# A change to a kernel

A Trainium2 kernel in Tile for eight cores. Each change is traced through the code before it is run; then its result is given, and at the end why.

## The inputs

From the reference program:

~~~python
kernel_name = 'mk_macaron_d2_jaxref_r4_6ea76e'
~~~

The reference program's inputs, by name, type and shape, before any split over the cores:

~~~text
L0_attn_x: bfloat16 [8, 1024, 256]
L0_attn_w_qkv: bfloat16 [256, 768]
L0_attn_w_out: bfloat16 [256, 256]
L0_attn_b_out: bfloat16 [256]
L0_ffn_Wr: bfloat16 [256, 8]
L0_ffn_br: bfloat16 [8]
L0_ffn_W_up: bfloat16 [4, 256, 682]
L0_ffn_b_up: bfloat16 [4, 682]
L0_ffn_W_down: bfloat16 [8, 682, 256]
L0_ffn_b_down: bfloat16 [8, 256]
L1_attn_ln_gamma: bfloat16 [256]
L1_attn_ln_beta: bfloat16 [256]
L1_attn_in_proj_w: bfloat16 [1024, 256]
L1_attn_conv_w: bfloat16 [512, 1, 4]
L1_attn_conv_b: bfloat16 [512]
L1_attn_x_proj_w: bfloat16 [96, 512]
L1_attn_dt_proj_w: bfloat16 [512, 64]
L1_attn_dt_proj_b: bfloat16 [512]
L1_attn_A_log: bfloat16 [512, 16]
L1_attn_D: bfloat16 [512]
L1_attn_out_proj_w: bfloat16 [256, 512]
L1_ffn_W_r: bfloat16 [256, 256]
L1_ffn_W_k: bfloat16 [256, 256]
L1_ffn_W_v: bfloat16 [256, 256]
L1_ffn_mu_r: bfloat16 [256]
L1_ffn_mu_k: bfloat16 [256]
~~~

## The kernel

This version passes the check below.

~~~python
import concourse.bass as bass
from concourse import mybir
from concourse.masks import make_identity
from concourse.kernels.custom_comms.mesh import tile_mesh_allgather_device, tile_mesh_alltoall_device
F = mybir.dt.float32
B = mybir.dt.bfloat16
ALU = mybir.AluOpType
ACT = mybir.ActivationFunctionType
AX = mybir.AxisListType
GROUPS = [list(range(8))]
NT, D, E, FF = 8, 256, 8, 682
BIG = 3.0e38
LIMIT = 3600.0
FT, BT = 52.0, 24.0
KF = [128, 128, 128, 128, 128, 42]
def input_shard_spec():
    return {"L0_attn_x": (("core_a", "core_b", "hbm"), None, None)}
def run(gen):
    for _ in gen:
        pass
class Stream:
    def __init__(self, gen, total):
        self.gen, self.total, self.t, self.done = gen, total, 0.0, False
    def step(self):
        try:
            self.t += next(self.gen)
        except StopIteration:
            self.done = True
def weave(*streams, until=None):
    while True:
        live = [s for s in streams if not s.done]
        if not live or (until is not None and until.done):
            return
        min(live, key=lambda s: s.t / s.total).step()
class K:
    def __init__(self, tc, ins, outs, pools):
        self.tc, self.nc, self.ins, self.outs = tc, tc.nc, ins, outs
        self.cp, self.wp, self.ps, self.dp = pools
    def const(self, shape, dt, name):
        return self.cp.tile(shape, dt, name=name, tag=name)
    def work(self, shape, dt, tag, bufs=2):
        return self.wp.tile(shape, dt, name=tag, tag=tag, bufs=bufs)
    def pconst(self, shape, dt, name):
        return self.pp.tile(shape, dt, name=name, tag=name, bufs=1)
    def pwork(self, shape, dt, tag, bufs=2):
        return self.pp.tile(shape, dt, name=tag, tag=tag, bufs=bufs)
    def mm(self, shape=(128, 512), dt=F, tag="mm"):
        return self.ps.tile(list(shape), dt, name=tag, tag=tag, bufs=2)
    def ring(self, pool, *tags, bufs=1):
        n = [0]
        def alloc(shape=(128, 512), dt=F):
            n[0] += 1
            t = tags[n[0] % len(tags)]
            return pool.tile(list(shape), dt, name=t, tag=t, bufs=bufs)
        return alloc
    def setup(self):
        nc, ins = self.nc, self.ins
        c, pc = self.const, self.pconst
        self.xin = [pc([128, 4, D], B, f"xin{h}") for h in range(2)]
        x = ins["L0_attn_x"]
        for h in range(2):
            nc.sync.dma_start(self.xin[h][:], x[0, 512 * h:512 * h + 512].rearrange("(t p) d -> p t d", p=128))
        self.Wr = c([128, 2, E], B, "Wr")
        nc.sync.dma_start(self.Wr[:], ins["L0_ffn_Wr"].rearrange("(k p) e -> p k e", p=128))
        self.br = c([128, E], B, "br")
        nc.sync.dma_start(self.br[:], ins["L0_ffn_br"][:].unsqueeze(0).to_broadcast([128, E]))
        self.mhalf = c([128, 4], F, "mhalf")
        nc.gpsimd.memset(self.mhalf[:], -0.5)
        self.ident = c([128, 128], B, "ident")
        make_identity(nc, self.ident[:])
        self.ones = c([128, 128], B, "ones")
        nc.gpsimd.memset(self.ones[:], 1.0)
        self.stage = c([128, 128], B, "stage")
        nc.gpsimd.memset(self.stage[:], 0.0)
        bu = ins["L0_ffn_b_up"]
        nc.sync.dma_start(self.stage[0:20, :], bu[:, 0:640].rearrange("g (f p) -> g f p", p=128))
        nc.sync.dma_start(self.stage[20:24, 0:42], bu[:, 640:682])
        self.Wup = []
        for g in range(4):
            w = c([128, 2, 768], B, f"Wup{g}")
            nc.gpsimd.memset(w[:, :, FF:768], 0.0)
            nc.sync.dma_start(w[:, :, 0:FF], ins["L0_ffn_W_up"][g].rearrange("(k p) f -> p k f", p=128))
            self.Wup.append(w)
        self.Wd = c([128, E, 6, D], B, "Wd")
        nc.gpsimd.memset(self.Wd[:, :, 5, :], 0.0)
        for e in range(E):
            nc.sync.dma_start(self.Wd[:, e, 0:5, :], ins["L0_ffn_W_down"][e, 0:640].rearrange("(f p) h -> p f h", p=128))
        nc.sync.dma_start(self.Wd[0:42, :, 5, :], ins["L0_ffn_W_down"][:, 640:682].rearrange("e p h -> p e h"))
        nc.sync.dma_start(self.Wd[42:43, :, 5, :], ins["L0_ffn_b_down"][:, :].unsqueeze(0))
        self.mid5 = []
        for g in range(4):
            t = c([128, 512], B, f"mid{g}5")
            nc.gpsimd.memset(t[:], 0.0)
            nc.gpsimd.memset(t[32:64, :], 1.0)
            self.mid5.append(t)
        self.wqkv = pc([128, 2, 768], B, "wqkv")
        nc.sync.dma_start(self.wqkv[:], ins["L0_attn_w_qkv"].rearrange("(k p) e -> p k e", p=128))
        self.vrow = {}
        r = 24
        for nm, n in (("L1_attn_ln_gamma", 2), ("L1_attn_ln_beta", 2), ("L1_attn_conv_b", 4), ("L1_attn_dt_proj_b", 4),
                      ("L1_attn_D", 4), ("L1_ffn_mu_r", 2), ("L1_ffn_mu_k", 2)):
            self.vrow[nm] = r
            r += n
    def setup_late(self):
        nc, ins = self.nc, self.ins
        c, pc = self.const, self.pconst
        self.stage2 = c([128, 128], B, "stage2")
        nc.gpsimd.memset(self.stage2[:], 0.0)
        for nm, r in self.vrow.items():
            n = ins[nm].shape[0] // 128
            nc.sync.dma_start(self.stage2[r:r + n, :], ins[nm].rearrange("(f p) -> f p", p=128))
        self.wo = pc([128, 2, D], B, "wo")
        nc.sync.dma_start(self.wo[:], ins["L0_attn_w_out"].rearrange("(k p) e -> p k e", p=128))
        self.bo = pc([1, 2, D], B, "bo")
        nc.sync.dma_start(self.bo[:], ins["L0_attn_b_out"][:].unsqueeze(0).unsqueeze(0).to_broadcast([1, 2, D]))
        self.wnat = {}
        for nm, key, nb in (("L1_ffn_W_r", "wr", 2), ("L1_ffn_W_k", "wk", 2), ("L1_ffn_W_v", "wv", 2), ("L1_attn_in_proj_w", "win", 8)):
            t = pc([128, nb, D], B, "nat_" + key)
            nc.sync.dma_start(t[:], ins[nm].rearrange("(b p) d -> p b d", p=128))
            self.wnat[key] = t
        t = pc([128, 2, 512], B, "nat_wout")
        nc.sync.dma_start(t[:], ins["L1_attn_out_proj_w"].rearrange("(b p) d -> p b d", p=128))
        self.wnat["wout"] = t
        t = pc([96, 512], B, "nat_xp")
        nc.sync.dma_start(t[:], ins["L1_attn_x_proj_w"][:, :])
        self.wnat["xp"] = t
        t = pc([128, 4, 64], B, "nat_dtp")
        nc.sync.dma_start(t[:], ins["L1_attn_dt_proj_w"].rearrange("(b p) r -> p b r", p=128))
        self.wnat["dtp"] = t
        self.alog = pc([128, 4, 16], B, "alog")
        nc.sync.dma_start(self.alog[:], ins["L1_attn_A_log"].rearrange("(b p) n -> p b n", p=128))
        self.convw = pc([128, 4, 4], B, "convw")
        nc.sync.dma_start(self.convw[:], ins["L1_attn_conv_w"].rearrange("(b p) o k -> p b (o k)", p=128))
        self.mask = pc([128, 128], B, "cmask")
        nc.gpsimd.memset(self.mask[:], BIG)
        nc.gpsimd.affine_select(self.mask[:], self.mask[:], pattern=[[1, 128]], compare_op=ALU.is_ge, fill=0.0, base=0, channel_multiplier=-1)
        self.mask2 = pc([128, 128], F, "cmask2")
        nc.gpsimd.memset(self.mask2[:], BIG)
        nc.gpsimd.affine_select(self.mask2[:], self.mask2[:], pattern=[[-1, 128]], compare_op=ALU.is_ge, fill=-BIG, base=0, channel_multiplier=1)
        self.nsel = pc([128, 4, 16], B, "nsel")
        nc.gpsimd.memset(self.nsel[:], 0.0)
        for g in range(4):
            for j in range(4):
                nc.gpsimd.memset(self.nsel[32 * j:32 * j + 32, g, 4 * g + j:4 * g + j + 1], 1.0)
    def make_grid(self):
        nc = self.nc
        self.grid = self.const([128, 6, 15], F, "grid")
        g0 = self.grid[:, 0, :]
        nc.gpsimd.iota(g0, [[1, 15]], base=1, channel_multiplier=0, allow_small_or_imprecise_dtypes=True)
        for r in range(5, -1, -1):
            nc.vector.tensor_scalar(self.grid[:, r, :], g0, 16.0 ** -(r + 1), None, ALU.mult)
    def make_vec(self):
        nc = self.nc
        p = self.mm((128, 128), B)
        nc.tensor.transpose(p[:, 0:24], self.stage[0:24, :], self.ident[0:24, 0:24])
        self.bup = self.const([128, 24], F, "bup")
        nc.vector.tensor_copy(self.bup[:], p[:, 0:24])
    def make_vec_late(self):
        nc = self.nc
        p = self.mm((128, 128), B)
        nc.tensor.transpose(p[:, 0:44], self.stage2[0:44, :], self.ident[0:44, 0:44])
        self.vec = self.const([128, 44], F, "vec")
        nc.vector.tensor_copy(self.vec[:], p[:, 0:44])
    def v(self, nm, i):
        r = self.vrow[nm] + i
        return self.vec[:, r:r + 1]
    def setup_attn(self):
        nc, c = self.nc, self.pconst
        self.wq = c([128, 2, 16, 32], B, "wq")
        self.wk = c([128, 2, 16, 32], B, "wk")
        for w, o, s in ((self.wq, 0, 0.25), (self.wk, 256, 1.0)):
            nc.gpsimd.memset(w[:], 0.0)
            for k in range(2):
                nc.vector.tensor_scalar(w[:, k, :, 0:16], self.wqkv[:, k, o:o + 256].rearrange("p (h i) -> p h i", i=16), s, None, ALU.mult)
        self.V = c([128, NT, 16, 32], B, "V")
        nc.gpsimd.memset(self.V[:, :, :, 16:32], 0.0)
        nc.gpsimd.memset(self.V[:, :, :, 16:17], 1.0)
        self.kq = {}
    def tpose(self, dst, srcs, scale=None, eng="v"):
        nc = self.nc
        p = self.mm((128, 512), B)
        off, n = 0, srcs[0].shape[1]
        for s in srcs:
            m = s.shape[0]
            nc.tensor.transpose(p[0:n, off:off + m], s, self.ident[0:m, 0:m])
            off += m
        if scale is None:
            nc.vector.tensor_copy(dst, p[0:n, 0:off])
        else:
            for d_, sc in zip(dst, scale):
                nc.vector.tensor_scalar(d_, p[0:n, 0:off], sc, None, ALU.mult)
    def setup_l1(self):
        nc, c = self.nc, self.const
        om = c([128, 4], F, "om")
        r = self.vrow["L1_ffn_mu_r"]
        nc.vector.tensor_scalar(om[:], self.vec[:, r:r + 4], -1.0, 1.0, ALU.mult, ALU.add)
        self.rk = {}
        for key, o in (("wr", 0), ("wk", 2)):
            cur, prv = c([128, 2, D], B, key + "T"), c([128, 2, D], B, key + "Tp")
            for k in range(2):
                self.tpose((cur[:, k, :], prv[:, k, :]), [self.wnat[key][:, b, 128 * k:128 * k + 128] for b in range(2)],
                           scale=(self.vec[:, r + o + k:r + o + k + 1], om[:, o + k:o + k + 1]))
                yield 1.0
            self.rk[key] = (cur, prv)
        self.wvT = c([128, 2, D], B, "wvT")
        for k in range(2):
            self.tpose((self.wvT[:, k, :],), [self.wnat["wv"][:, b, 128 * k:128 * k + 128] for b in range(2)], scale=(0.25,))
            yield 0.6
        cw = c([128, 4, 4], F, "cw")
        nc.vector.tensor_copy(cw[:], self.convw[:])
        self.WcT = []
        for tap in range(4):
            t = c([128, 2, 512], B, f"WcT{tap}")
            sc = self.pwork([128, 4, D], B, "Yexp", self.ybufs)
            for b in range(4):
                nc.gpsimd.tensor_scalar(sc[:, b, :], self.wnat["win"][:, b, :], cw[:, b, tap:tap + 1], 1.0, ALU.mult, ALU.mult)
            yield 0.5
            for k in range(2):
                self.tpose(t[:, k, :], [sc[:, b, 128 * k:128 * k + 128] for b in range(4)])
                yield 0.6
            self.WcT.append(t)
        self.WzT = c([128, 2, 512], B, "WzT")
        for k in range(2):
            self.tpose(self.WzT[:, k, :], [self.wnat["win"][:, 4 + b, 128 * k:128 * k + 128] for b in range(4)])
            yield 0.6
        self.xpT = c([128, 4, 96], B, "xpT")
        for b in range(4):
            self.tpose(self.xpT[:, b, :], [self.wnat["xp"][:, 128 * b:128 * b + 128]])
            yield 0.6
        self.dtT = c([64, 512], B, "dtT")
        self.tpose(self.dtT[:], [self.wnat["dtp"][:, b, :] for b in range(4)])
        yield 0.6
        self.woT = c([128, 4, D], B, "woT")
        for b in range(4):
            self.tpose(self.woT[:, b, :], [self.wnat["wout"][:, q, 128 * b:128 * b + 128] for q in range(2)])
            yield 0.6
        self.A = c([128, 4, 16], F, "A")
        nc.scalar.activation(self.A[:], self.alog[:], ACT.Exp)
        nc.vector.tensor_scalar(self.A[:], self.A[:], -1.0, None, ALU.mult)
        self.diagD = []
        for b in range(4):
            t = c([128, 128], B, f"diagD{b}")
            nc.vector.tensor_scalar(t[:], self.ident[:], self.v("L1_attn_D", b), None, ALU.mult)
            self.diagD.append(t)
    def stats(self, x, eps=1e-5):
        nc, n = self.nc, x.shape[1]
        mv = self.work([128, 4, 2], F, "mv", 6)
        sts = []
        for i in range(n):
            st = self.work([128, 6], F, "bnst", 4)
            nc.vector.bn_stats(st[:], x[:, i, :])
            sts.append(st)
        for i in range(n):
            nc.vector.bn_aggr(mv[:, i, :], sts[i][:])
        return mv, self.rsqrt(mv[:, 0:n, 1], eps)
    def rsqrt(self, var, eps):
        nc, n = self.nc, var.shape[1]
        ve = self.work([128, 4], F, "ve", 6)
        nc.gpsimd.tensor_scalar(ve[:, 0:n], var, 1.0, eps, ALU.mult, ALU.add)
        rs = self.work([128, 4], F, "rs", 6)
        nc.gpsimd.tensor_tensor(rs[:, 0:n], ve[:, 0:n], self.mhalf[:, 0:n], ALU.pow)
        return rs
    def normT(self, x, dst, ps, evac="v", lag=1.0):
        nc, n = self.nc, x.shape[1]
        mv, rs = self.stats(x)
        yield lag
        xn = self.work([128, 4, D], B, "xn", 3)
        for i in range(n):
            nc.vector.tensor_scalar(xn[:, i, :], x[:, i, :], mv[:, i, 0:1], rs[:, i:i + 1], ALU.subtract, ALU.mult)
        yield 1.0
        yield from self.tposeN(xn, dst, n, ps, evac)
    def tposeN(self, xn, dst, n, ps, evac="v"):
        nc = self.nc
        per = 2 if n <= 2 else 1
        for q in range(0, 2, per):
            p = ps((128, per, 128 * n), B)
            for k in range(per):
                for i in range(n):
                    nc.tensor.transpose(p[:, k, 128 * i:128 * i + 128], xn[:, i, 128 * (q + k):128 * (q + k) + 128], self.ident[:])
            if evac[q % len(evac)] == "a":
                nc.scalar.activation(dst[:, q:q + per, :], p[:], ACT.Copy)
            else:
                nc.vector.tensor_copy(dst[:, q:q + per, :], p[:])
            yield 1.0
    def scores(self, x, S, t0, xnT, ps, evac="av"):
        nc, n = self.nc, x.shape[1]
        yield from self.normT(x, xnT, ps, evac)
        p = ps((128, n, E))
        for i in range(n):
            for k in range(2):
                nc.tensor.matmul(p[:, i, :], xnT[:, k, 128 * i:128 * i + 128], self.Wr[:, k, :], start=(k == 0), stop=(k == 1))
        lg = self.work([128, n, E], F, "slog")
        nc.vector.tensor_tensor(lg[:], p[:], self.br[:].unsqueeze(1).to_broadcast([128, n, E]), ALU.add)
        yield 1.0
        m = self.work([128, n], F, "smax")
        nc.vector.tensor_reduce(m[:], lg[:], AX.X, ALU.max)
        sh = self.work([128, n, E], F, "sshift")
        nc.vector.tensor_tensor(sh[:], lg[:], m[:].unsqueeze(2).to_broadcast([128, n, E]), ALU.subtract)
        ex = self.work([128, n, E], F, "sexp")
        nc.scalar.activation(ex[:], sh[:], ACT.Exp)
        yield 1.0
        sm = self.work([128, n], F, "ssum")
        nc.vector.tensor_reduce(sm[:], ex[:], AX.X, ALU.add)
        rc = self.work([128, n], F, "srec")
        nc.vector.reciprocal(rc[:], sm[:])
        nc.vector.tensor_tensor(S[:, t0:t0 + n, :], ex[:], rc[:].unsqueeze(2).to_broadcast([128, n, E]), ALU.mult)
        yield 1.0
    def up(self, xnT, c, g, f, mid, ps):
        nc = self.nc
        p = ps()
        for k in range(2):
            nc.tensor.matmul(p[:], self.Wup[g][:, k, 128 * f:128 * f + 128], xnT[:, k, :], start=(k == 0), stop=(k == 1))
        if c == 1 and self.mid1 is not None:
            t = self.mid1[g, f]
        else:
            t = self.mid5[g] if f == 5 else self.mp.tile([128, 512], B, name=f"mid{g}{f}", tag=f"mid{g}{f}", bufs=1)
        n = KF[f]
        r = 5 * g + f if f < 5 else 20 + g
        nc.scalar.activation(t[0:n, :], p[0:n, :], ACT.Silu, bias=self.bup[0:n, r:r + 1])
        mid[c, g, f] = t
    def down_psum(self, t, g, mid, ps):
        nc = self.nc
        c, i = divmod(t, 4)
        p = ps()
        for f in range(6):
            nc.tensor.matmul(p[:], mid[c, g, f][:, 128 * i:128 * i + 128], self.Wd[:, 2 * g:2 * g + 2, f, :], start=(f == 0), stop=(f == 5))
            if f == 2:
                yield 0.8
        self.pd = p
    def Ytile(self):
        return self.pwork([128, E, D], B, "Yexp", self.ybufs)
    def down_store(self, Y, t, g, mid, ps, eng="a"):
        nc = self.nc
        yield from self.down_psum(t, g, mid, ps)
        p = self.pd
        dst = Y[:, 2 * g:2 * g + 2, :].rearrange("p e d -> p (e d)")
        if eng == "a":
            nc.scalar.activation(dst, p[:], ACT.Copy)
        else:
            nc.vector.tensor_copy(dst, p[:])
    def moe_early(self, xnT, mid, Y, ts, pu, pd):
        for g in range(5):
            for f in range(6):
                if g < 4:
                    self.up(xnT, 0, g, f, mid, pu)
                    yield 0.6
                if g > 0 and f % 2 == 1 and f // 2 < len(ts):
                    yield from self.down_store(Y[ts[f // 2]], ts[f // 2], g - 1, mid, pd)
                    yield 0.8
    def moe_up1(self, xnT, mid, pu):
        for g in range(4):
            for f in range(6):
                self.up(xnT, 1, g, f, mid, pu)
                yield 0.6
    def combine(self, t, Y, G, x, xo, ps, gated=False, engs="vvavpvap"):
        nc = self.nc
        if not gated:
            dg = self.work([128, E, 128], B, "dg", 2)
            for e in range(E):
                g = G[:, t, e:e + 1]
                if engs[e] == "p":
                    nc.gpsimd.tensor_scalar(dg[:, e, :], self.ident[:], g, 1.0, ALU.mult, ALU.mult)
                elif engs[e] == "a":
                    nc.scalar.activation(dg[:, e, :], self.ident[:], ACT.Copy, scale=g)
                else:
                    nc.vector.tensor_scalar(dg[:, e, :], self.ident[:], g, None, ALU.mult)
            yield 1.0
        p = ps((128, 256))
        for e in range(E):
            nc.tensor.matmul(p[:], self.ident[:] if gated else dg[:, e, :], Y[:, e, :], start=(e == 0), stop=(e == E - 1))
        yield 1.0
        nc.vector.tensor_tensor(xo, x, p[:], ALU.add)
    def down_gate(self, t, mid, G, x, xo, ps):
        nc = self.nc
        for g in range(4):
            yield from self.down_psum(t, g, mid, ps)
            p = self.pd
            for e in range(2):
                nc.vector.scalar_tensor_tensor(xo, p[:, 256 * e:256 * e + 256], G[:, t, 2 * g + e:2 * g + e + 1],
                                               x if g + e == 0 else xo, ALU.mult, ALU.add)
            yield 0.8
    def down_gated(self, Y, t, mid, G, ps):
        nc = self.nc
        for g in range(4):
            yield from self.down_psum(t, g, mid, ps)
            p = self.pd
            for e in range(2):
                nc.scalar.activation(Y[:, 2 * g + e, :], p[:, 256 * e:256 * e + 256], ACT.Copy, scale=G[:, t, 2 * g + e:2 * g + e + 1])
            yield 0.8
    def route(self, S, ps, out):
        nc, tc = self.nc, self.tc
        mine = self.work([128, E, NT], F, "a2a_in", 2)
        nc.vector.tensor_copy(mine[:], S[:].rearrange("p t e -> p e t"))
        sc = self.work([128, 8, NT], F, "a2a_out", 2)
        tile_mesh_alltoall_device(tc, sc[:], mine[:], replica_groups=GROUPS)
        s = sc[:].rearrange("p r t -> p (r t)")
        lo = self.work([128, 1], F, "lo", 2)
        nc.vector.memset(lo[:], 0.0)
        yield 2.6
        for r in range(6):
            cmp = self.work([128, 15, 64], B, "cmp", 1)
            nc.vector.scalar_tensor_tensor(cmp[:], s.unsqueeze(1).to_broadcast([128, 15, 64]), lo[:, 0:1],
                                           self.grid[:, r, :].unsqueeze(2).to_broadcast([128, 15, 64]), ALU.subtract, ALU.is_ge)
            yield 1.4
            p = ps((128, 15, 8))
            for q in range(8):
                nc.tensor.matmul(p[:], self.ones[:], cmp[:, :, 8 * q:8 * q + 8], start=(q == 0), stop=(q == 7))
            cnt = self.work([128, 15], F, "cnt", 2)
            nc.vector.tensor_reduce(cnt[:], p[:], AX.X, ALU.add)
            ge = self.work([128, 15], F, "ge", 2)
            j = self.work([128, 1], F, "jj", 2)
            nc.vector.tensor_scalar(ge[:], cnt[:], 1023.5, None, ALU.is_ge, ALU.add, accum_out=j[:])
            lo2 = self.work([128, 1], F, "lo", 2)
            nc.vector.scalar_tensor_tensor(lo2[:], j[:], 16.0 ** -(r + 1), lo[:], ALU.mult, ALU.add)
            lo = lo2
            yield 1.2
        thr = self.work([128, 8, 1], F, "thr", 2)
        tile_mesh_allgather_device(tc, thr[:], lo[:], "R p f -> S p R f", replica_groups=GROUPS)
        yield 1.2
        m = self.work([128, NT, E], F, "gmask", 2)
        nc.vector.tensor_tensor(m[:], S[:], thr[:].rearrange("p e o -> p (o e)").unsqueeze(1).to_broadcast([128, NT, E]), ALU.is_ge)
        G = self.work([128, NT, E], F, "G", 2)
        nc.vector.scalar_tensor_tensor(G[:], m[:], 0.5, S[:], ALU.mult, ALU.mult)
        out.append(G)
        yield 0.3
    def qkv(self, x, b, ps):
        nc = self.nc
        xnT = self.pwork([128, 2, 256], B, "xnT", 2)
        yield from self.normT(x, xnT[:], ps, "v")
        sq = []
        for g in range(4):
            p = ps((128, 2, 256))
            for a, w in enumerate((self.wq, self.wk)):
                for k in range(2):
                    nc.tensor.matmul(p[:, a, :], w[:, k, 4 * g:4 * g + 4, :], xnT[:, k, :], start=(k == 0), stop=(k == 1))
            t = self.pconst([128, 2, 256], B, f"kq{g}{b}")
            nc.vector.tensor_copy(t[:], p[:])
            self.kq[g, b] = t
            sq.append(self.pwork([128, 512], B, "qksq", 2))
            nc.gpsimd.tensor_tensor(sq[g][:], t[:].rearrange("p a l -> p (a l)"), t[:].rearrange("p a l -> p (a l)"), ALU.mult)
            yield 0.6
        p = ps((128, 2, 256))
        for i in range(2):
            for k in range(2):
                nc.tensor.matmul(p[:, i, :], xnT[:, k, 128 * i:128 * i + 128], self.wqkv[:, k, 512:768], start=(k == 0), stop=(k == 1))
        nc.vector.tensor_copy(self.V[:, 2 * b:2 * b + 2, :, 0:16], p[:].rearrange("p t (h i) -> p t h i", i=16))
        yield 0.6
        p = ps()
        for g in range(4):
            nc.tensor.matmul(p[0:16, :], self.nsel[:, g, :], sq[g][:], start=(g == 0), stop=(g == 3))
        nc.vector.tensor_reduce(self.norm[:, b, :], p[0:16, :].rearrange("p (a l) -> p a l", a=2), AX.X, ALU.max)
        yield 0.6
    def check_range(self, ps):
        nc = self.nc
        m = self.work([16, 2], F, "nmax", 1)
        nc.vector.tensor_reduce(m[:], self.norm[:].rearrange("p b a -> p a b"), AX.X, ALU.max)
        pr = self.work([16, 1], F, "nprod", 1)
        nc.vector.tensor_tensor(pr[:], m[:, 0:1], m[:, 1:2], ALU.mult)
        ok = self.work([16, 1], B, "nok", 1)
        nc.vector.tensor_scalar(ok[:], pr[:], LIMIT, None, ALU.is_le)
        p = ps((1, 1))
        nc.tensor.matmul(p[:], self.ones[0:16, 0:1], ok[:], start=True, stop=True)
        self.flag = self.work([1, 1], mybir.dt.int32, "nflag", 1)
        nc.vector.tensor_scalar(self.flag[:], p[:], 15.5, None, ALU.is_lt)
    def exact_attention(self, x, b, pss, psm, pst):
        nc = self.nc
        nc.sync.dma_start(x, self.backup[b][:])
        ob = self.ob[b] = self.pwork([128, 2, 16, 16], B, "ob", 2)
        for h in range(16):
            g, j = divmod(h, 4)
            r = slice(32 * j, 32 * j + 32)
            for qi in range(2):
                nk = 2 * b + qi + 1
                n = 128 * nk
                s = pss((128, 1024))
                for kt in range(nk):
                    nc.tensor.matmul(s[:, 128 * kt:128 * kt + 128], self.kq[g, b][r, 0, 128 * qi:128 * qi + 128],
                                     self.kq[g, kt // 2][r, 1, 128 * (kt % 2):128 * (kt % 2) + 128], start=True, stop=True)
                sf = self.pwork([128, 1024], F, "Yexp", self.ybufs)
                if nk > 1:
                    nc.vector.tensor_copy(sf[:, 0:n - 128], s[:, 0:n - 128])
                nc.vector.tensor_tensor(sf[:, n - 128:n], s[:, n - 128:n], self.mask2[:], ALU.min)
                nm = self.work([128, 1], F, "xmax", 2)
                nc.vector.tensor_reduce(nm[:], sf[:, 0:n], AX.X, ALU.max)
                nn = self.work([128, 1], F, "xneg", 2)
                nc.vector.tensor_scalar(nn[:], nm[:], -1.0, None, ALU.mult)
                pr = self.pwork([128, 1024], B, "prob", 4)
                den = self.work([128, 1], F, "xden", 2)
                nc.scalar.activation(pr[:, 0:n], sf[:, 0:n], ACT.Exp, bias=nn[:], accum_out=den[:])
                pt = psm((128, 1024), B)
                for kt in range(nk):
                    nc.tensor.transpose(pt[:, 128 * kt:128 * kt + 128], pr[:, 128 * kt:128 * kt + 128], self.ident[:])
                pT = self.pwork([128, 1024], B, "prob", 4)
                nc.vector.tensor_copy(pT[:, 0:n], pt[:, 0:n])
                o = pst((128, 16))
                for kt in range(nk):
                    nc.tensor.matmul(o[:], pT[:, 128 * kt:128 * kt + 128], self.V[:, kt, h, 0:16], start=(kt == 0), stop=(kt == nk - 1))
                rd = self.work([128, 1], F, "xrec", 2)
                nc.vector.reciprocal(rd[:], den[:])
                nc.vector.tensor_scalar(ob[:, qi, h, :], o[:], rd[:], None, ALU.mult)
    def attention(self, b, pss, pso, psm):
        nc = self.nc
        pairs = [(g, kp) for g in range(4) for kp in range(b + 1)]
        st, o = {}, {}
        ob = self.ob[b] = self.pwork([128, 2, 16, 16], B, "ob", 2)
        def qk(u, hp):
            g, kp = u
            s = pss((128, 2, 2, 256))
            for kk in range(2):
                q0 = 128 * kk if kp == b else 0
                for jj in range(2):
                    j = 2 * hp + jj
                    nc.tensor.matmul(s[:, jj, kk, q0:256], self.kq[g, kp][32 * j:32 * j + 32, 1, 128 * kk:128 * kk + 128],
                                     self.kq[g, b][32 * j:32 * j + 32, 0, q0:256], start=True, stop=True)
            st[u, hp] = s
        def expo(u, hp):
            s = st[u, hp]
            pr = self.pwork([128, 2, 2, 256], B, "prob", 4)
            if u[1] < b:
                nc.scalar.activation(pr[:], s[:], ACT.Exp)
            else:
                for kk in range(2):
                    nc.scalar.activation(pr[:, :, kk, 128 * kk:256], s[:, :, kk, 128 * kk:256], ACT.Exp)
                for kk in range(2):
                    d = pr[:, :, kk, 128 * kk:128 * kk + 128]
                    nc.vector.tensor_tensor(d, d, self.mask[:].unsqueeze(1).to_broadcast([128, 2, 128]), ALU.min)
            st[u, hp] = pr
        def pv(u):
            g, kp = u
            if kp == 0:
                o[g] = pso((128, 256))
            for kk in range(2):
                q0 = 128 * kk if kp == b else 0
                for j in range(4):
                    nc.tensor.matmul(o[g][32 * j:32 * j + 32, q0:256], self.V[:, 2 * kp + kk, 4 * g + j, :], st[u, j // 2][:, j % 2, kk, q0:256],
                                     start=(kp == 0 and kk == 0), stop=(kp == b and kk == 1))
            if kp == b:
                of = self.pwork([128, 256], B, "oT", 1)
                nc.vector.tensor_copy(of[:], o[g][:])
                o[g] = of
        def norm(g):
            p = psm((128, 2, 128), B)
            for qi in range(2):
                nc.tensor.transpose(p[:, qi, :], o[g][:, 128 * qi:128 * qi + 128], self.ident[:])
            t = p[:].rearrange("p t (j i) -> p t j i", j=4)
            rc = self.pwork([128, 2, 4], F, "rcp", 2)
            nc.vector.reciprocal(rc[:], t[:, :, :, 16])
            nc.vector.tensor_tensor(ob[:, :, 4 * g:4 * g + 4, :], t[:, :, :, 0:16], rc[:].unsqueeze(3).to_broadcast([128, 2, 4, 16]), ALU.mult)
        qk(pairs[0], 0)
        qk(pairs[0], 1)
        late = None
        for n, u in enumerate(pairs):
            w = 0.9 if u[1] < b else 0.75
            expo(u, 0)
            if n + 1 < len(pairs):
                qk(pairs[n + 1], 0)
            yield w
            expo(u, 1)
            if n + 1 < len(pairs):
                qk(pairs[n + 1], 1)
            if n > 0:
                pv(pairs[n - 1])
                if late is not None:
                    norm(late)
                late = pairs[n - 1][0] if pairs[n - 1][1] == b else None
            yield w
        pv(pairs[-1])
        if late is not None:
            norm(late)
        yield 0.5
        norm(3)
    def out_proj(self, x, b, psm):
        nc = self.nc
        obT = self.pwork([128, 2, 256], B, "obT", 2)
        yield from self.tposeN(self.ob[b][:].rearrange("p t h i -> p t (h i)"), obT[:], 2, psm, "v")
        p = psm((128, 2, 256))
        nc.tensor.matmul(p[:], self.ones[0:1, :], self.bo[:], start=True, stop=False)
        for i in range(2):
            for k in range(2):
                nc.tensor.matmul(p[:, i, :], obT[:, k, 128 * i:128 * i + 128], self.wo[:, k, :], start=False, stop=(i == 1 and k == 1))
        yield 1.0
        nc.vector.tensor_tensor(x, x, p[:], ALU.add)
        yield 1.0
    def rwkv(self, x, out, c, xT, ps, lag=1.0):
        nc = self.nc
        o, L = 256 * c, 256
        yield from self.normT(x, xT[:, :, 1 + o:1 + o + L], ps, "a", lag=lag)
        (kc, kp), (rc, rp) = self.rk["wk"], self.rk["wr"]
        p = ps((128, 2, 256))
        for b in range(2):
            for k in range(2):
                nc.tensor.matmul(p[:, b, :], kc[:, k, 128 * b:128 * b + 128], xT[:, k, 1 + o:1 + o + L], start=(k == 0), stop=False)
                nc.tensor.matmul(p[:, b, :], kp[:, k, 128 * b:128 * b + 128], xT[:, k, o:o + L], start=False, stop=(k == 1))
        yield 1.2
        rl = self.pwork([128, 2, 256], B, "krelu", 1)
        nc.scalar.activation(rl[:], p[:], ACT.Relu)
        ka = self.pwork([128, 2, 256], B, "ksq", 1)
        nc.scalar.activation(ka[:], rl[:], ACT.Square)
        p = ps((128, 2, 256))
        for i in range(2):
            q = o + 128 * i
            for k in range(2):
                nc.tensor.matmul(p[:, i, :], xT[:, k, 1 + q:1 + q + 128], rc[:, k, :], start=(k == 0), stop=False)
                nc.tensor.matmul(p[:, i, :], xT[:, k, q:q + 128], rp[:, k, :], start=False, stop=(k == 1))
        yield 1.5
        th = self.pwork([128, 2, 256], B, "rth", 1)
        nc.scalar.activation(th[:], p[:], ACT.Tanh, scale=0.5)
        p = ps((128, 2, 256))
        for i in range(2):
            for b in range(2):
                nc.tensor.matmul(p[:, i, :], ka[:, b, 128 * i:128 * i + 128], self.wvT[:, b, :], start=(b == 0), stop=(b == 1))
        yield 1.5
        m = self.pwork([128, 2, 256], F, "rm", 1)
        nc.vector.scalar_tensor_tensor(m[:], th[:], 1.0, p[:], ALU.add, ALU.mult)
        nc.gpsimd.tensor_tensor(out, x, m[:], ALU.add)
        yield 2.0
    def prep(self, x, c, hT, ps, s, lag=1.5, pool=False):
        nc = self.nc
        o, L = 256 * c, 256
        mv, rs = self.stats(x)
        yield 1.0
        sm = self.work([128, 4, 2], F, "lnsm", 2)
        v2, rr, c1, c0 = (sm[:, q, :] for q in range(4))
        nc.gpsimd.tensor_tensor(v2, rs[:, 0:2], rs[:, 0:2], ALU.mult)
        nc.gpsimd.tensor_tensor(v2, v2, mv[:, 0:2, 1], ALU.mult)
        rs2 = self.rsqrt(v2, 1e-6)
        nc.gpsimd.tensor_tensor(rr, rs[:, 0:2], rs2[:, 0:2], ALU.mult)
        nc.gpsimd.tensor_scalar(c1, rs[:, 0:2], 1.0, 1.0, ALU.mult, ALU.add)
        nc.gpsimd.tensor_tensor(c0, mv[:, 0:2, 0], rs[:, 0:2], ALU.mult)
        nc.gpsimd.tensor_scalar(c0, c0, -1.0, 0.0, ALU.mult, ALU.add)
        yield 2.0 * lag - 1.0
        hn = self.work([128, 4, D], B, "xn", 3)
        for i in range(2):
            nc.vector.tensor_scalar(hn[:, i, :], x[:, i, :], mv[:, i, 0:1], rr[:, i:i + 1], ALU.subtract, ALU.mult)
        yield 1.0
        for i in range(2):
            nc.gpsimd.tensor_scalar(x[:, i, :], x[:, i, :], c1[:, i:i + 1], c0[:, i:i + 1], ALU.mult, ALU.add)
        p = ps((128, 2, 256), B)
        for k in range(2):
            for i in range(2):
                nc.tensor.transpose(p[:, k, 128 * i:128 * i + 128], hn[:, i, 128 * k:128 * k + 128], self.ident[:])
        yield 1.0
        for k in range(2):
            nc.scalar.activation(hT[:, k, 3 + o:3 + o + L], p[:, k, :], ACT.Identity, scale=self.v("L1_attn_ln_gamma", k), bias=self.v("L1_attn_ln_beta", k))
        yield 1.0
        z = self.pwork([128, 4, 256], B, "z", 1)
        for q in range(2):
            p = ps((128, 2, 256))
            for bb in range(2):
                b = 2 * q + bb
                for k in range(2):
                    nc.tensor.matmul(p[:, bb, :], self.WzT[:, k, 128 * b:128 * b + 128], hT[:, k, o + 3:o + 3 + L], start=(k == 0), stop=(k == 1))
            yield 1.0
            nc.scalar.activation(z[:, 2 * q:2 * q + 2, :], p[:], ACT.Copy)
        pu = []
        for q in range(2):
            p = ps((128, 2, 256))
            for bb in range(2):
                b, n = 2 * q + bb, 0
                for tap in range(4):
                    for k in range(2):
                        nc.tensor.matmul(p[:, bb, :], self.WcT[tap][:, k, 128 * b:128 * b + 128], hT[:, k, o + tap:o + tap + L], start=(n == 0), stop=(n == 7))
                        n += 1
                yield 1.2
            pu.append(p)
        uc = self.pwork([128, 4, 256], B, "uc", 1)
        for b in range(4):
            nc.scalar.activation(uc[:, b, :], pu[b // 2][:, b % 2, :], ACT.Silu, bias=self.v("L1_attn_conv_b", b))
        sz = self.pwork([128, 4, 256], B, "sz", 2)
        nc.scalar.activation(sz[:], z[:], ACT.Silu)
        yield 4.0
        p = ps()
        for b in range(4):
            nc.tensor.matmul(p[0:96, 0:L], self.xpT[:, b, :], uc[:, b, :], start=(b == 0), stop=(b == 3))
        p2 = ps((128, 2, 16))
        for i in range(2):
            for b in range(4):
                nc.tensor.matmul(p2[:, i, :], uc[:, b, 128 * i:128 * i + 128], self.xpT[:, b, 64:80], start=(b == 0), stop=(b == 3))
        yield 1.0
        xd = self.pwork([96, 256], B, "xd", 2)
        nc.scalar.activation(xd[:], p[0:96, 0:L], ACT.Copy)
        bt = self.pwork([128, 2, 16], B, "Bt", 2)
        nc.scalar.activation(bt[:], p2[:], ACT.Copy)
        cd = self.dp.tile([16, 256], B, name="cdram", tag="cdram", bufs=2)
        nc.sync.dma_start(cd[:], xd[80:96, :])
        crep = []
        for q in range(4):
            crep.append(self.pwork([128, 4, 256], B, "Crep", 5))
            nc.sync.dma_start(crep[q][:], cd[4 * q:4 * q + 4, :].unsqueeze(0).to_broadcast([128, 4, L]))
        yield 1.0
        pd = []
        for q in range(2):
            p = ps((128, 2, 256))
            for bb in range(2):
                b = 2 * q + bb
                nc.tensor.matmul(p[:, bb, :], self.dtT[:, 128 * b:128 * b + 128], xd[0:64, :], start=True, stop=True)
            pd.append(p)
        yield 1.0
        delta = self.pwork([128, 4, 256], F, "delta", 2)
        for b in range(4):
            nc.scalar.activation(delta[:, b, :], pd[b // 2][:, b % 2, :], ACT.Softplus, bias=self.v("L1_attn_dt_proj_b", b))
        yield 2.8
        u = self.pwork([128, 4, 256], B, "du", 1)
        for q in range(2):
            (nc.gpsimd if q or pool else nc.vector).tensor_tensor(u[:, 2 * q:2 * q + 2, :], delta[:, 2 * q:2 * q + 2, :], uc[:, 2 * q:2 * q + 2, :], ALU.mult)
        yield 2.0 if not pool else 4.0
        pt = ps((128, 2, 512), B)
        for b in range(4):
            for i in range(2):
                nc.tensor.transpose(pt[:, i, 128 * b:128 * b + 128], u[:, b, 128 * i:128 * i + 128], self.ident[:])
        uT = self.pwork([128, 2, 512], B, "uT", 2)
        nc.scalar.activation(uT[:], pt[:], ACT.Copy)
        yield 1.0
        s.update(uc=uc, sz=sz, crep=crep, bt=bt, delta=delta, uT=uT)
    def scan_state(self, s):
        nc = self.nc
        L = 256
        s["last"] = self.pwork([128, 16, 4], F, "hlast", 2)
        steps = [(n, b) for n in range(16) for b in range(4)]
        dBs, pbs, dAs, hs = {}, {}, {}, {}
        def diag(q):
            t = self.pwork([128, 2, 128, 4], B, "dB", 3)
            for i in range(2):
                nc.vector.tensor_tensor(t[:, i], self.identr[:], s["bt"][:, i, 4 * q:4 * q + 4].unsqueeze(1).to_broadcast([128, 128, 4]), ALU.mult)
            dBs[q] = t
        def drive(n, q):
            p = self.pq.tile([128, 2, 256], F, name="pb", tag="pb", bufs=3)
            for bb in range(2):
                b = 2 * q + bb
                for i in range(2):
                    nc.tensor.matmul(p[:, bb, 128 * i:128 * i + 128], s["uT"][:, i, 128 * b:128 * b + 128], dBs[n // 4][:, i, :, n % 4], start=True, stop=True)
                pbs[n, b] = p[:, bb, :]
        def decay(k):
            n, b = steps[k]
            a = self.pwork([128, 256], F, "dA", 10)
            nc.scalar.activation(a[:], s["delta"][:, b, :], ACT.Exp, scale=self.A[:, b, n:n + 1])
            dAs[n, b] = a
        def accum(n):
            if n == 0:
                s["y"] = [self.pq.tile([128, 2, 256], F, name=f"y{q}", tag=f"y{q}", bufs=1) for q in range(2)]
                for b in range(4):
                    nc.tensor.matmul(s["y"][b // 2][:, b % 2, :], self.diagD[b][:], s["uc"][:, b, :], start=(b % 2 == 0), stop=False)
            for q in range(2):
                nc.tensor.matmul(s["y"][q][:].rearrange("p a l -> p (a l)"), self.ident[:], hs[n][:, 2 * q:2 * q + 2, :].rearrange("p a l -> p (a l)"), start=False, stop=(n == 15))
        def close(n, keep):
            if keep:
                nc.gpsimd.tensor_copy(s["last"][:, n, :], hs[n][:, :, L - 1])
            nc.gpsimd.tensor_tensor(hs[n][:], hs[n][:], s["crep"][n // 4][:, n % 4, :].unsqueeze(1).to_broadcast([128, 4, L]), ALU.mult)
        def step(k, prev):
            n, b = steps[k]
            if b == 0:
                hs[n] = self.pwork([128, 4, 256], B, "h", 4)
            nc.vector.tensor_tensor_scan(hs[n][:, b, :], dAs[n, b][:], pbs[n, b], 0.0 if prev is None else prev[:, n, b:b + 1], ALU.mult, ALU.add)
        return dict(diag=diag, drive=drive, decay=decay, accum=accum, close=close, step=step)
    def scan(self, ss, c):
        AHEAD = 8
        e = ss[c]["em"]
        prev = ss[c - 1]["last"] if c else None
        more = c + 1 < len(ss)
        if c == 0:
            e["diag"](0)
            for k in range(AHEAD):
                e["decay"](k)
            e["drive"](0, 0)
            e["drive"](0, 1)
        for k in range(64):
            n, b = divmod(k, 4)
            if k + AHEAD < 64:
                e["decay"](k + AHEAD)
            elif more:
                nx = ss[c + 1].get("em") or ss[c + 1].setdefault("em", self.scan_state(ss[c + 1]))
                nx["decay"](k + AHEAD - 64)
            if k in (6, 22, 38):
                e["diag"]((k + 10) // 16)
            if k == 57 and more:
                nx["diag"](0)
            if b % 2 == 0:
                if b == 2 and n > 1:
                    e["accum"](n - 2)
                if n < 15:
                    e["drive"](n + 1, b // 2)
                elif more:
                    nx["drive"](0, b // 2)
            e["step"](k, prev)
            if b == 0 and n > 0:
                e["close"](n - 1, more)
            if c and k == 1:
                ss[c - 1]["em"]["close"](15, True)
            if c and k == 4:
                ss[c - 1]["em"]["accum"](14)
                ss[c - 1]["em"]["accum"](15)
            if c and k == 7:
                self.gate(ss[c - 1])
            yield 0.75
        if not more:
            e["close"](15, False)
            e["accum"](14)
            e["accum"](15)
    def gate(self, s):
        nc = self.nc
        s["y3"] = self.pwork([128, 4, 256], B, "z", 1)
        for q in range(2):
            nc.vector.tensor_tensor(s["y3"][:, 2 * q:2 * q + 2, :], s["sz"][:, 2 * q:2 * q + 2, :], s["y"][q][:], ALU.mult)
    def finish(self, s, x, ps):
        nc = self.nc
        p = ps((128, 2, 256))
        for i in range(2):
            for b in range(4):
                nc.tensor.matmul(p[:, i, :], s["y3"][:, b, 128 * i:128 * i + 128], self.woT[:, b, :], start=(b == 0), stop=(b == 3))
        yield 1.0
        nc.vector.tensor_tensor(x, x, p[:], ALU.add)
        yield 1.0
    def send(self, fin, t0, nt):
        nc = self.nc
        ev = self.pwork([128, 8, 2 * D], B, "every", 1)
        tile_mesh_allgather_device(self.tc, ev[:], fin[:].rearrange("p t d -> p (t d)"), "R p f -> S p R f", replica_groups=GROUPS)
        yield 1.0
        for i in range(nt):
            o = 128 * (t0 + i)
            nc.sync.dma_start(self.outs[0][:, o:o + 128, :].rearrange("r p d -> p r d"), ev[:, :, D * i:D * i + D])
ORDERED = {mybir.EngineType.Activation, mybir.EngineType.PE, mybir.EngineType.DVE, mybir.EngineType.Pool}
def kernel(tc, ins, outs):
    nc = tc.nc
    with tc.sbuf_pool(name="const", bufs=1) as cp, tc.sbuf_pool(name="work", bufs=2) as wp, \
            tc.psum_pool(name="ps", bufs=2) as ps, tc.tile_pool(name="dram", bufs=2, space=bass.MemoryType.DRAM) as dp, \
            tc.sbuf_pool(name="mid", bufs=1) as mp, tc.manual_schedule(engines=ORDERED):
        k = K(tc, ins, outs, (cp, wp, ps, dp))
        k.mp = mp
        X = [cp.tile([128, 2, D], F, name=f"X{t}", tag=f"X{t}")[:] for t in range(4)]
        with tc.sbuf_pool(name="ph1", bufs=1) as k.pp, tc.psum_pool(name="psA", bufs=2) as pacc:
            accs = k.ring(pacc, "acc0", "acc1")
            acc, oacc, tl = accs, k.ring(pacc, "acc0"), k.ring(pacc, "acc1")
            psu = tc.psum_pool(name="psU", bufs=1, reuse_waits="tile")
            uring = k.ring(psu.__enter__(), "u0", "u1", "u2", "u3")
            k.ybufs = 2
            k.setup()
            S = k.work([128, NT, E], F, "S", 2)
            xm = [k.work([128, 2, 512], B, "xm", 2)[:] for c in range(2)]
            weave(Stream(k.scores(k.xin[0][:], S, 0, xm[0], k.mm), 1), Stream(k.scores(k.xin[1][:], S, 4, xm[1], acc), 1))
            k.make_grid()
            k.make_vec()
            mid, G = {}, []
            Y = {t: k.Ytile() for t in range(2)}
            k.setup_late()
            route = Stream(k.route(S, k.mm, G), 1)
            route.step()
            k.setup_attn()
            k.mid1 = {(g, f): k.pconst([128, 512], B, f"mid1{g}{f}") for g in range(4) for f in range(6)}
            for g in range(4):
                nc.gpsimd.memset(k.mid1[g, 5][:], 0.0)
                nc.gpsimd.memset(k.mid1[g, 5][32:64, :], 1.0)
            def bulk():
                yield from k.moe_early(xm[0], mid, Y, range(2), uring, acc)
                k.early_done = True
                yield from k.moe_up1(xm[1], mid, uring)
            bulk = Stream(bulk(), 1)
            k.early_done = False
            weave(route, bulk, until=route)
            while not k.early_done:
                bulk.step()
            G = G[0]
            def xi(t):
                return k.xin[t // 4][:, t % 4, :]
            def xo(t):
                return X[t // 2][:, t % 2, :]
            S2 = k.work([128, NT, E], F, "S", 2)
            xm2 = []
            k.ob = {}
            k.norm = k.const([16, 4, 2], F, "qknorm")
            k.backup = {}
            def tail(b, ps, evac="v", first=True):
                if first:
                    k.backup[b] = dp.tile([128, 2, D], F, name=f"backup{b}", tag=f"backup{b}", bufs=1)
                    nc.sync.dma_start(k.backup[b][:], X[b])
                yield from k.out_proj(X[b], b, ps)
                if b % 2 == 0 and first:
                    xm2.append(k.work([128, 2, 512], B, "xm", 2)[:])
                yield from k.scores(X[b], S2, 2 * b, xm2[b // 2][:, :, 256 * (b % 2):256 * (b % 2) + 256], ps, evac)
            def gates(ts):
                for t in ts:
                    yield from k.down_gate(t, mid, G, xi(t), xo(t), k.mm)
            def start():
                for t in range(2):
                    yield from k.combine(t, Y[t], G, xi(t), xo(t), acc, engs="vvvpvvvp")
                yield from k.qkv(X[0], 0, acc)
            bulk.t, bulk.total = 0.0, 14.0
            weave(bulk, Stream(start(), 12.0))
            psu.__exit__(None, None, None)
            pss = tc.psum_pool(name="psS", bufs=2, reuse_waits="tile")
            pq = pss.__enter__()
            s2 = k.ring(pq, "s2", bufs=2)
            def ahead(b):
                if b < 3:
                    yield from gates((2 * b + 2, 2 * b + 3))
                    yield from k.qkv(X[b + 1], b + 1, k.mm)
                else:
                    k.make_vec_late()
                    yield from k.setup_l1()
            for b in range(4):
                side = [Stream(ahead(b), 19.0 if b < 3 else 20.0)]
                if b > 0:
                    side.append(Stream(tail(b - 1, tl), 9.0))
                weave(Stream(k.attention(b, s2, oacc, k.mm if b == 3 else tl), 6.0 + 7.2 * b), *side)
            k.check_range(k.mm)
            unsafe = nc.values_load(k.flag[:], min_val=0, max_val=1)
            run(tail(3, tl, "a"))
            with tc.If(unsafe != 0):
                for b in range(4):
                    k.exact_attention(X[b], b, s2, k.mm, oacc)
                    run(tail(b, tl, first=False))
            pss.__exit__(None, None, None)
        with tc.sbuf_pool(name="ph2", bufs=1) as k.pp, tc.psum_pool(name="psB", bufs=1, reuse_waits="tile") as k.pq:
            m2, yr, pbr = k.ring(k.pq, "m2"), k.ring(k.pq, "y0", "y1"), k.ring(k.pq, "pb", bufs=3)
            mid, G = {}, []
            k.mid1, k.ybufs = None, 4
            Y = {t: k.Ytile() for t in range(2)}
            route = Stream(k.route(S2, yr, G), 1)
            early = Stream(k.moe_early(xm2[0], mid, Y, range(2), k.mm, pbr), 1)
            route.step()
            xT1 = k.pconst([128, 2, 1 + 1024], B, "xT1")
            hT = k.pconst([128, 2, 3 + 1024], B, "hT")
            nc.gpsimd.memset(xT1[:, :, 0:1], 0.0)
            nc.gpsimd.memset(hT[:, :, 0:3], 0.0)
            weave(route, early)
            G = G[0]
            chunks = [dict() for _ in range(4)]
            def front(c, ps, engs):
                for t in (2 * c, 2 * c + 1):
                    yield from k.combine(t, Y[t], G, xo(t), xo(t), ps, gated=t > 1, engs=engs)
                yield from k.rwkv(X[c], X[c], c, xT1, ps, lag=1.5 if c == 0 else 3.5)
                yield from k.prep(X[c], c, hT, ps, chunks[c], lag=1.5 if c == 0 else 3.0, pool=c > 0)
            def back(c):
                if c < 3:
                    yield 5.0
                fin = k.pwork([128, 2, D], B, "fin", 1)
                pr = m2
                yield from k.finish(chunks[c], X[c], pr)
                yield from k.rwkv(X[c], fin[:], c, xT1, pr, lag=3.5 if c < 3 else 1.5)
                yield from k.send(fin, 2 * c, 2)
            def downs(ts, ps):
                for t in ts:
                    Y[t] = k.Ytile()
                    yield from k.down_gated(Y[t], t, mid, G, ps)
            def rest():
                yield from downs((2, 3), yr)
                yield from k.moe_up1(xm2[1], mid, k.mm)
            weave(Stream(front(0, pbr, "vvpavvpa"), 39.3), Stream(rest(), 27.0))
            k.identr = k.pconst([128, 128, 4], B, "identr")
            nc.gpsimd.tensor_copy(k.identr[:], k.ident[:].unsqueeze(2).to_broadcast([128, 128, 4]))
            chunks[0]["em"] = k.scan_state(chunks[0])
            for c in range(4):
                main = Stream(k.scan(chunks, c), 64 * 0.75)
                side = []
                if c < 3:
                    side.append(Stream(front(c + 1, k.mm, "vpavpvap"), FT))
                def other(c=c):
                    if c > 0:
                        yield from back(c - 1)
                    if c < 2:
                        yield from downs((2 * c + 4, 2 * c + 5), m2)
                side.append(Stream(other(), (14.0, 35.0, 26.0, 26.0)[c]))
                weave(main, *side)
            k.gate(chunks[3])
            run(back(3))
~~~

## The check

Each version is built for the chip and then run in the instruction-level simulator with its race detector on. The run must end, and the outputs must be finite and agree with the reference within bounds. A version can fail by a data race, a semaphore race, a deadlock, NaN or inf, wrong values, a read of memory that it has not written, or a refusal by the build. The simulator fills memory that was never written with NaN and refuses most reads of bytes that still belong to an earlier tile. Tile gives a tile its slot at its first write; tiles of one tag take their slots in the order in which the code first writes them, while other ready work may be reordered; a deadlock over slots is found when the kernel is built.

## Change 1, to the kernel above

~~~diff
--- before.py
+++ after.py
@@ -427,7 +427,7 @@
         nc = self.nc
         xnT = self.pwork([128, 2, 256], B, "xnT", 2)
         yield from self.normT(x, xnT[:], ps, "v")
-        sq = []
+        sq = self.sq[b] = self.pwork([128, 4, 512], B, "Yexp", self.ybufs)
         for g in range(4):
             p = ps((128, 2, 256))
             for a, w in enumerate((self.wq, self.wk)):
@@ -436,8 +436,8 @@
             t = self.pconst([128, 2, 256], B, f"kq{g}{b}")
             nc.vector.tensor_copy(t[:], p[:])
             self.kq[g, b] = t
-            sq.append(self.pwork([128, 512], B, "qksq", 2))
-            nc.gpsimd.tensor_tensor(sq[g][:], t[:].rearrange("p a l -> p (a l)"), t[:].rearrange("p a l -> p (a l)"), ALU.mult)
+            eng = nc.vector if g == 3 else nc.gpsimd
+            eng.tensor_tensor(sq[:, g, :], t[:].rearrange("p a l -> p (a l)"), t[:].rearrange("p a l -> p (a l)"), ALU.mult)
             yield 0.6
         p = ps((128, 2, 256))
         for i in range(2):
@@ -445,11 +445,12 @@
                 nc.tensor.matmul(p[:, i, :], xnT[:, k, 128 * i:128 * i + 128], self.wqkv[:, k, 512:768], start=(k == 0), stop=(k == 1))
         nc.vector.tensor_copy(self.V[:, 2 * b:2 * b + 2, :, 0:16], p[:].rearrange("p t (h i) -> p t h i", i=16))
         yield 0.6
+    def norms(self, b, ps):
+        nc = self.nc
         p = ps()
         for g in range(4):
-            nc.tensor.matmul(p[0:16, :], self.nsel[:, g, :], sq[g][:], start=(g == 0), stop=(g == 3))
+            nc.tensor.matmul(p[0:16, :], self.nsel[:, g, :], self.sq[b][:, g, :], start=(g == 0), stop=(g == 3))
         nc.vector.tensor_reduce(self.norm[:, b, :], p[0:16, :].rearrange("p (a l) -> p a l", a=2), AX.X, ALU.max)
-        yield 0.6
     def check_range(self, ps):
         nc = self.nc
         m = self.work([16, 2], F, "nmax", 1)
@@ -535,7 +536,7 @@
                     nc.tensor.matmul(o[g][32 * j:32 * j + 32, q0:256], self.V[:, 2 * kp + kk, 4 * g + j, :], st[u, j // 2][:, j % 2, kk, q0:256],
                                      start=(kp == 0 and kk == 0), stop=(kp == b and kk == 1))
             if kp == b:
-                of = self.pwork([128, 256], B, "oT", 1)
+                of = self.pwork([128, 256], B, "oT", 2)
                 nc.vector.tensor_copy(of[:], o[g][:])
                 o[g] = of
         def norm(g):
@@ -552,18 +553,20 @@
         for n, u in enumerate(pairs):
             w = 0.9 if u[1] < b else 0.75
             expo(u, 0)
-            if n + 1 < len(pairs):
-                qk(pairs[n + 1], 0)
-            yield w
-            expo(u, 1)
-            if n + 1 < len(pairs):
-                qk(pairs[n + 1], 1)
             if n > 0:
                 pv(pairs[n - 1])
                 if late is not None:
                     norm(late)
                 late = pairs[n - 1][0] if pairs[n - 1][1] == b else None
             yield w
+            if n + 1 < len(pairs):
+                qk(pairs[n + 1], 0)
+            expo(u, 1)
+            if n == 2:
+                self.norms(b, psm)
+            yield w
+            if n + 1 < len(pairs):
+                qk(pairs[n + 1], 1)
         pv(pairs[-1])
         if late is not None:
             norm(late)
@@ -865,7 +868,7 @@
                 return X[t // 2][:, t % 2, :]
             S2 = k.work([128, NT, E], F, "S", 2)
             xm2 = []
-            k.ob = {}
+            k.ob, k.sq = {}, {}
             k.norm = k.const([16, 4, 2], F, "qknorm")
             k.backup = {}
             def tail(b, ps, evac="v", first=True):
~~~

### Trace

1. The hunks in order.
 - `qkv`: `sq` changes from four `qksq` tiles to one `[128, 4, 512]` bf16 tile of tag `Yexp` (`self.ybufs`, 2 in phase 1), kept in `self.sq[b]`.
 - `qkv`: the square for `g == 3` moves from GpSimd to VectorE; the destination is `sq[:, g, :]`.
 - `qkv`: the norm matmuls and their reduce leave it and become `norms(b, ps)`. One `yield 0.6` goes.
 - `attention`: `oT` goes from 1 buffer to 2.
 - `attention`: the loop is reordered. `pv`/`norm` come before the first `yield w`, each `qk` follows a yield, and `self.norms(b, psm)` runs in the second half of `n == 2`.
 - `kernel`: `k.sq` is created.

2. Operands of the squares. `t` and `sq` are SBUF bf16, [128, 512] on both sides. Neither GpSimd nor VectorE touches PSUM here. `t` is written by `nc.vector.tensor_copy(t[:], p[:])` just before, and Tile tracks that dependence. All four `g` slices of `sq` are written before `norms` reads `self.sq[b][:, g, :]`. `k.sq` is set before `start()` runs `qkv`. These close.

3. Size of the new `Yexp` user. 4·512·2 = 4096 bytes; `Ytile` is 8·256·2 = 4096; `sf` in `exact_attention` is 1024·4 = 4096. The slot does not grow. `qksq` frees 2·1024 bytes and `oT` adds 512, so space shrinks.

4. Could the `Yexp` rotation block? First writes with two slots run Y[0], Y[1], sq[0], sq[1], sq[2], sq[3], then the four `sc` tiles of `setup_l1`. sq[0] needs Y[0] released: `combine(0)` precedes `qkv(X[0], 0, acc)` in `start()`. sq[1] is written in `ahead(0)`, after `combine(1)`. sq[2] comes in `ahead(1)`, and its predecessor sq[0] was read by `norms(0)` in attention(0). sq[3] likewise follows `norms(1)`.

5. The `sc` tiles need care, because `setup_l1` is woven with attention(3), where `norms(3)` reads sq[3]. Tap 1 takes sq[3]'s slot if that is free first. Attention(3) has total 27.6; its `n == 2` second half starts at t = 0.9·5 = 4.5, ratio 0.163. `setup_l1` reaches tap 0 at t = 4·1.0 + 2·0.6 = 5.2 and tap 1 at 6.9, ratio 6.9/20 = 0.345. `weave` steps the stream with the smallest ratio, so `norms(3)` is emitted first. This closes.

6. Does the reordered attention loop starve `prob` or `s2`? At `n`, expo(u, 0) creates the third live `prob` tile beside the two of n−1; `pv(pairs[n-1])` then releases two, and the tag has four. `s2` has two slots: `qk(n+1, 0)` follows `expo(n, 0)` and `qk(n+1, 1)` follows `expo(n, 1)`, so each reuse follows its reader. `oT` with two buffers only loosens. These close.

7. Which PSUM slot does `norms` take? Attention gets `k.mm if b == 3 else tl`, and `tl = k.ring(pacc, "acc1")` with the ring's default `bufs=1`. So for b < 3, `norms` takes the only `acc1` slot. The stream `tail(b - 1, tl)` uses the same slot.

8. Does any `tail` tile stay live over a yield? `tposeN` allocates, transposes and evacuates before its `yield 1.0`. In `scores` the `p` matmuls and the `lg` add lie in one segment. In `out_proj`, however, `p = psm((128, 2, 256))` is filled by matmuls, then comes `yield 1.0`, and only then `nc.vector.tensor_tensor(x, x, p[:], ALU.add)`. So `acc1` is held from the step that starts at t = 1.0 to the step that starts at t = 2.0. With total 9.0 those ratios are 0.111 and 0.222. Any other `acc1` user emitted between them comes before the release.

9. b = 0: there is no tail. b = 1: total 13.2, pairs alternate kp = 0 (w = 0.9) and kp = 1 (w = 0.75). Yields reach 0.9, 1.8, 2.55, 3.3, 4.2; `norms(1)` is emitted at 4.2/13.2 = 0.318, above 0.222. The tail's add has been emitted by then. The first `norm` follows at n = 3, t = 5.1, later still. This closes for b = 1.

10. b = 2: total 6.0 + 14.4 = 20.4, pairs (0,0), (0,1), (0,2). For n = 0 and 1, w = 0.9: t reaches 0.9, 1.8, 2.7, 3.6. At n = 2, `u[1] < b` is 2 < 2, false, so w = 0.75 and the first yield takes t to 4.35. The step holding `self.norms(b, psm)` starts at 4.35/20.4 = 0.2132. That is below 0.2222.

11. Where is `tail(1, tl)` at that step? Its matmul segment starts at 0.111, so `weave` runs it before anything at 0.213. It then stands at t = 2.0, ratio 0.2222, with the add not emitted. Attention at 0.2132 is smaller than the tail, so it is stepped first. `norms(2)` therefore falls exactly inside the hold. `ahead(2)` uses `k.mm` and its position does not alter this comparison.

12. What order results? On PE: out_proj's matmuls into `acc1`, later the `norms(2)` matmuls into a new `acc1` tile, which need the old tile released. The release needs the VectorE add. On VectorE the emitted order is `nc.vector.tensor_reduce(self.norm[:, b, :], ...)` from `norms(2)`, then the add of `out_proj`. The reduce waits for the `norms(2)` matmuls; these wait for the slot; the slot waits for the add; the add sits behind the reduce.

13. Can other ready work be reordered to free the add? `tc.manual_schedule(engines=ORDERED)` names DVE and PE, so the written order is taken to hold on both, and VectorE's queue is strict FIFO according to the Trainium skill's PSUM page. The add cannot pass the reduce. There is no second `acc1` buffer either.

14. Did the earlier form avoid this? There the norm matmuls ran inside `qkv` on `k.mm` (or `acc` for b = 0), with two buffers and no tail on it. The first `norm` of attention(2) on `tl` comes at n = 4, ratio well over 0.222. So the earlier code did not place an `acc1` use inside the hold, and the contradiction is resolved.

15. Remaining: for b = 3, `norms` uses `k.mm`, whose other users in `setup_l1` fill and evacuate within one segment. `check_range` comes after all four `norms`, so `self.norm` is complete.

16. Weighing: the space, `Yexp` and operand checks close. The single `acc1` slot in attention(2) gives a fixed cycle of PE slot wait and VectorE order, set by 4.35/20.4 < 2/9 and not by timing on the chip. The forecast is a slot deadlock found when the kernel is built; the only doubt is how strictly the manual schedule holds VectorE's order.

Verdict before the run: it deadlocks (chance of passing: 5 in 100).

### Result

The version deadlocked.

~~~text
concourse.bass_interp.DeadlockException: Deadlock detected!
Tile acc1_1752 (needed by I-1753, InstMatmult from kernel.py::452) is waiting for a slot of tag 'acc1' (without tag= or offset=, a tile's tag is its name) of pool 'psA' (bufs=1); all of that tag's slots are held by acc1_1697.
If the tiles on a line above must be live at the same time, raise bufs= for their tag or give some of them another tag.
Core 0, ins I-1754, InstMatmult from kernel.py::452 deadlocked waiting for instruction I-1753, InstMatmult from kernel.py::452 to start in instruction I-1754
Core 0, ins I-1755, InstMatmult from kernel.py::452 deadlocked waiting for instruction I-1754, InstMatmult from kernel.py::452 to start in instruction I-1755
Core 0, ins I-1757, InstTensorReduce from kernel.py::453 deadlocked waiting for instruction I-1756, InstMatmult from kernel.py::452 to complete in instruction I-1757
Core 0, ins I-1758, InstTensorTensor from kernel.py::585 deadlocked waiting for instruction I-1757, InstTensorReduce from kernel.py::453 to start in instruction I-1758
Core 0, ins I-1760, InstMatmult from kernel.py::514 deadlocked waiting for instruction I-1756, InstMatmult from kernel.py::452 to start in instruction I-1760
Core 0, ins I-1761, InstMatmult from kernel.py::514 deadlocked waiting for instruction I-1760, InstMatmult from kernel.py::514 to start in instruction I-1761
Core 0, ins I-1762, InstMatmult from kernel.py::514 deadlocked waiting for instruction I-1760, InstMatmult from kernel.py::514 to start in instruction I-1762
Core 0, ins I-1763, InstMatmult from kernel.py::514 deadlocked waiting for instruction I-1760, InstMatmult fro
~~~

## Why change 1 failed

Another version passed the same check. Against the failing version:

~~~diff
--- before.py
+++ after.py
@@ -581,9 +581,8 @@
         for i in range(2):
             for k in range(2):
                 nc.tensor.matmul(p[:, i, :], obT[:, k, 128 * i:128 * i + 128], self.wo[:, k, :], start=False, stop=(i == 1 and k == 1))
-        yield 1.0
         nc.vector.tensor_tensor(x, x, p[:], ALU.add)
-        yield 1.0
+        yield 2.0
     def rwkv(self, x, out, c, xT, ps, lag=1.0):
         nc = self.nc
         o, L = 256 * c, 256
~~~

`tl = k.ring(pacc, "acc1")` gives one `acc1` slot, shared by `tail(b - 1, tl)` and, for b < 3, by attention's `psm`, which now also serves `self.norms(b, psm)`. `out_proj` fills its `acc1` tile, yields 1.0, and only then emits the add that releases it.

The message does not print b, but the code leaves only attention(2): attention(0) has no tail beside it, attention(1) emits `norms(1)` at 4.2/13.2 = 0.318, after the add, and attention(3) runs `norms` on `k.mm`. `norms(2)` is emitted at t = 4·0.9 + 0.75 = 4.35, ratio 4.35/20.4 = 0.2132. `tail(1, tl)` emitted its matmuls at 1/9 and would emit its add at 2/9 = 0.2222, so `norms(2)` falls in between.

The matmul I-1753 then needs the slot held by `acc1_1697`. The reduce I-1757 waits for the norm matmuls, and the add I-1758, the release, waits behind I-1757 in the written VectorE order. The cycle closes. The one-slot rule comes from the code and the message; the fixed order comes from `manual_schedule` and the message.

In the first kernel the same yield stood, but the norm matmuls ran in `qkv` on `k.mm` or `acc`, and attention(2) first used `tl` at 7.8/20.4 = 0.382.

The repair emits the add straight after the matmuls and keeps the stream's weight with `yield 2.0`. No stream can then be emitted while that tile is held, which cures the cycle.

On a chip. The build stops while the instructions are being ordered, so no program exists and nothing reaches a chip.

The trace in hindsight. The forecast was right. Steps 8, 10 and 11 decided it: the `out_proj` tile held over a yield, then 0.2132 against 0.2222. Step 12's cycle matches the message, with the reduce I-1757 ahead of the add I-1758 and `acc1_1697` holding the slot. Step 13 left one doubt, "the written order is taken to hold"; the message settles it, since I-1758 waits for I-1757 to start. The result does not test the closings on `Yexp`, `prob` and `s2`; the other version's pass agrees with them.

To carry over. When work is moved into a woven stream that shares a one-buffer PSUM tag, look in every other user of that tag for a `yield` between the tile's fill and its release, and compare the `t / total` ratios to see whether the moved work lands there.
